# A change to a kernel

A Trainium2 kernel in raw Bass. Each change is traced through the code before it is run; then its result is given, and at the end why.

## The inputs

From the reference program:

~~~python
kernel_name = 'mk_gnn_preln_d4_gnn_r64_c1bc0d'
~~~

The reference program's inputs, by name, type and shape:

~~~text
x: float32 [100000, 128]
src: int32 [25000]
dst: int32 [25000]
edge_attr_128: float32 [25000, 128]
edge_type_9: int32 [25000]
L0_gnn_W_neigh1: float32 [128, 128]
L0_gnn_W_self1: float32 [128, 128]
L0_gnn_b_self1: float32 [128]
L0_gnn_W_neigh2: float32 [128, 128]
L0_gnn_W_self2: float32 [128, 128]
L0_gnn_b_self2: float32 [128]
L0_gnn_W_neigh3: float32 [128, 128]
L0_gnn_W_self3: float32 [128, 128]
L0_gnn_b_self3: float32 [128]
L1_gnn_W_O: float32 [128, 128]
L1_gnn_b_O: float32 [128]
L1_gnn_W_I: float32 [128, 128]
L1_gnn_b_I: float32 [128]
L1_gnn_W_S: float32 [128, 128]
L1_gnn_b_S: float32 [128]
L1_gnn_gamma: float32 [128]
L1_gnn_beta: float32 [128]
L2_gnn_W_msg: float32 [128, 128]
L2_gnn_b_msg: float32 [128]
L2_gnn_edge_embed: float32 [9, 128]
L2_gnn_W_ih: float32 [384, 128]
L2_gnn_W_hh: float32 [384, 128]
L2_gnn_b_ih: float32 [384]
L2_gnn_b_hh: float32 [384]
L3_gnn_W: float32 [128, 128]
L3_gnn_b: float32 [128]
~~~

## The kernel

This version passes the check below. Parts that the changes do not touch are left out, as marked.

~~~python
from contextlib import ExitStack
import concourse.bass as bass
from concourse import mybir
F32 = mybir.dt.float32
BF16 = mybir.dt.bfloat16
I32 = mybir.dt.int32
ALU = mybir.AluOpType
ACT = mybir.ActivationFunctionType
AX = mybir.AxisListType
D = 128
TILE = 4
ROWS = TILE * 128
EP = 125
EG = TILE * EP
# ... lines 15 to 17 left out
def sweep(eng, first, n, last, body, unroll=4, back=3, ahead=3, special=1):
# ... lines 19 to 23 left out
        for first, n, last, _, body in parts:
# ... lines 25 to 35 left out
def slot_value(g, s, slots=4):
# ... lines 37 to 39 left out
        self.nc, self.ctx, self.N, self.E = nc, ctx, N, E
    def sb(self, name, shape, dt=F32):
        return self.ctx.enter_context(self.nc.sbuf_tensor(name, shape, dt))
    def sem(self, name):
        return self.ctx.enter_context(self.nc.semaphore(name))
# ... lines 45 to 49 left out
def load_weights(nc, m, a):
# ... lines 51 to 77 left out
    raw = early.enter_context(nc.sbuf_tensor("weights_raw", [128, len(mats), D], F32))
# ... lines 79 to 102 left out
        def _(pool):
            nc.gpsimd.memset(m.ident[:], 0.0).then_inc(s_ms, 1)
            nc.gpsimd.memset(m.ones[:], 1.0).then_inc(s_ms, 1)
            nc.gpsimd.memset(m.col["eps"], LN_EPS).then_inc(s_ms, 1)
            nc.gpsimd.memset(m.minus_half[:], -0.5).then_inc(s_ms, 1)
            nc.gpsimd.iota(ids[:], [[0, 1]], base=0, channel_multiplier=1, allow_small_or_imprecise_dtypes=True).then_inc(s_ms, 1)
            pool.wait_ge(s_ms, 5)
            nc.gpsimd.affine_select(out=m.ident[:], in_=m.ident[:], compare_op=ALU.not_equal, fill=1.0, base=0,
                                    pattern=[[-1, 128]], channel_multiplier=1).then_inc(s_id, 1)
        @block.tensor
        def _(pe):
            pe.wait_ge(s_id, 1)
            pe.wait_ge(s_in, 16 * (len(mats) + len(cols) + 4))
            for k in range(len(mats)):
                if k >= 8:
                    pe.wait_ge(s_c, k - 7)
                nc.tensor.transpose(m.bank[k % 8][:, 0:128], raw[:, k, :], m.ident[:]).then_inc(s_t, 1)
# ... lines 120 to 132 left out
                    nc.vector.tensor_tensor(rest[k + 1][:], rest[k][:], piece[k][:], ALU.subtract).then_inc(s_b, 1)
    early.close()
class Phase:
    def __init__(self, m, name):
        self.m, self.name, self.stack, self.used = m, name, ExitStack(), []
    def sb(self, name, shape, dt=F32):
        return self.stack.enter_context(self.m.nc.sbuf_tensor(f"{self.name}_{name}", shape, dt))
    def slots(self, name, shape, dt=F32, count=4):
        return [self.sb(f"{name}_{k}", shape, dt) for k in range(count)]
    def sem(self, name):
        self.used.append(self.m.nc.alloc_semaphore(f"{self.name}_{name}"))
        return self.used[-1]
# ... lines 145 to 152 left out
class Flow:
# ... lines 154 to 162 left out
            self.wait(sem, g + 1)
# ... lines 164 to 171 stand in the diff
            eng.wait_ge(sems[v], per * len(range(v, n, 4)))
class DenseFirst:
    def __init__(self, nc, m, a, P, first_group, n):
        N = m.N
        x_dram = a["x"]
        sb, groups = P.sb, -(-N // ROWS)
        last_chunk = first_group + n == groups
        x = [sb(f"x{k}", [128, TILE, D]) for k in range(4)]
        xb = [sb(f"xb{k}", [128, TILE, D]) for k in range(4)]
# ... lines 181 to 193 left out
        s_x = P.sems("d1_x_in")
# ... lines 195 to 346 left out
                        last = nc.tensor.matmul(pG[:, j * D:(j + 1) * D], hT[q][:, j * 128:(j + 1) * 128], m.w["S"],
                                                start=True, stop=True)
# ... lines 349 to 363 left out
def beside(nc, m, a, P, chunk, sync=None, vector=None, gpsimd=None, tensor=None, sync_once=None, sync_end=None, vector_end=None,
           gpsimd_end=None):
# ... lines 366 to 372 left out
        def _(sp):
            if sync_once:
                sync_once(sp)
            sweeps(sp, dense.sync, sync)
            dense.stored(sp)
            if sync_end:
                sync_end(sp)
        @block.vector
        def _(dve):
            sweeps(dve, dense.vector, vector)
            if vector_end:
                vector_end(dve)
        @block.scalar
        def _(act):
            sweeps(act, dense.scalar, None)
        @block.gpsimd
        def _(pool):
            sweeps(pool, dense.gpsimd, gpsimd)
            if gpsimd_end:
                gpsimd_end(pool)
        @block.tensor
        def _(pe):
            sweeps(pe, dense.tensor, tensor)
def order_edges(nc, m, a):
    E = m.E
    T = E // EP
    n = T // TILE
    SPAN = E // EP
    PIECE = E // 5
# ... lines 402 to 409 stand in the diff
        b, blate = P.sb("borders", [EP - 1, 2], I32), P.sb("border_descents", [EP - 1, 1])
        total, flag = P.sb("descents_of_row", [EP, 1]), P.sb("unsorted", [1, 1], I32)
        s_d, s_v, s_t, s_c = P.sem("keys"), P.sem("dve"), P.sem("pe"), P.sem("copied")
        with nc.Block() as block:
            @block.sync
            def _(sp):
                sp.dma_start(d[:], a["dst"].rearrange("(p t) -> p t", p=EP)).then_inc(s_d, 16)
                sp.dma_start(b[:], a["dst"][SPAN - 1:SPAN - 1 + (EP - 1) * SPAN].rearrange("(p t) -> p t", t=SPAN)[:, 0:2]).then_inc(s_d, 16)
                for k in ("dst", "src", "edge_type_9"):
                    sp.dma_start(m.edge[k].rearrange("(p t) -> p t", p=EP), a[k].rearrange("(p t) -> p t", p=EP)).then_inc(s_c, 16)
# ... lines 420 to 425 stand in the diff
                dve.wait_ge(s_d, 32)
# ... lines 427 to 434 left out
            def _(pe):
                pe.wait_ge(s_v, 3)
                nc.tensor.matmul(m.bank[0][0:1, 0:1], total[:], m.ones[0:EP, 0:1], start=True, stop=False)
                nc.tensor.matmul(m.bank[0][0:1, 0:1], blate[:], m.ones[0:EP - 1, 0:1], start=False, stop=True).then_inc(s_t, 1)
        unsorted = nc.values_load(flag[0:1, 0:1], min_val=0, max_val=1)
        keys, less = P.sb("all_keys", [EP, E]), P.sb("less", [EP, PIECE])
# ... lines 441 to 445 left out
        idx = P.sb("idx", [EP, TILE], I32)
        word = {k: P.sb("words_" + k, [EP, TILE], I32) for k in tables}
        ea = P.sb("ea", [EP, TILE, D])
        s_l, s_r, s_k, s_p, s_q, s_a, s_e, s_o = (P.sem("r_" + k) for k in ("cols", "raw", "keys", "ones", "rank", "all", "ea", "out"))
        s_w = P.sem("r_words")
        with nc.Block() as block:
# ... lines 452 to 458 stand in the diff
                        if c:
                            sp.wait_ge(s_k, c)
# ... lines 461 to 514 left out
def edges_setup(nc, m, a):
    N, E = m.N, m.E
    T = E // EP
    TC = T // 2
# ... lines 519 to 521 left out
    m.T, m.TC = T, TC
    m.kext = m.sb("dst_keys", [128, T])
    m.inv_d = m.sb("inverse_degree_dst", [128, T])
    m.inv_s = m.sb("inverse_degree_src", [128, T])
# ... lines 526 to 528 left out
    m.csrc = m.sb("src_keys", [EP, T])
    m.ccorr = m.sb("edges_in_other_tiles", [EP, T])
    m.before = m.sb("before", [EP, TILE, EG])
# ... lines 532 to 536 left out
    m.i_dstf = m.sb("i_dstf", [EP, T], I32)
    m.i_tb = m.sb("i_tb", [EP, T], I32)
# ... lines 539 to 549 stand in the diff
    m.KS = nc.dram_tensor("keys_src", [T, EP], F32, kind="Internal").ap()
    m.KT = nc.dram_tensor("keys_type", [T, EP], F32, kind="Internal").ap()
    NODES = nc.dram_tensor("degree_and_position", [LOW * NH, 2], F32, kind="Internal").ap()
    keep = ExitStack()
    def sb(name, shape, dt=F32):
        return keep.enter_context(nc.sbuf_tensor("es_" + name, shape, dt))
# ... lines 556 to 568 left out
    ccorr, before = m.ccorr, m.before
    csrc = m.csrc
    total = sb("total", [EP, T])
    t1, t2, t3 = (sb(k, [EP, T]) for k in ("t1", "t2", "t3"))
    posf, epos = sb("posf", [EP, T]), sb("epos", [EP, T])
# ... lines 574 to 585 left out
    s_p, s_v, s_t, s_st = m.sem("es_pool"), m.sem("es_dve"), m.sem("es_pe"), m.sem("es_out")
# ... lines 587 to 590 left out
    with nc.Block() as block:
        @block.sync
        def _(sp):
# ... lines 594 to 602 left out
            for c in range(2):
                for k, table in ((0, m.KD), (1, m.KS), (2, m.KT)):
                    sp.dma_start(table[c * TC:(c + 1) * TC, :], rf[k][c][:]).then_inc(s_st, 16)
            sp.wait_ge(s_st, 16 * 6)
        @block.gpsimd
# ... lines 608 to 615 stand in the diff
            nc.gpsimd.memset(m.kext[:], -5.0).then_inc(s_p, 1)
            nc.gpsimd.memset(m.inv_d[:], 0.0).then_inc(s_p, 1)
            nc.gpsimd.memset(m.ind[:], 0.0).then_inc(s_p, 1)
            pool.wait_ge(s_p, 9)
            for c in range(TILE):
                nc.gpsimd.affine_select(out=before[:, c, :], in_=before[:, c, :], compare_op=ALU.is_gt, fill=0.0,
                                        base=c * EP, pattern=[[-1, EG]], channel_multiplier=1).then_inc(s_p, 1)
# ... lines 623 to 777 left out
        beside(nc, m, a, P, 0, gpsimd=store_positions, gpsimd_end=lambda pool: finish(pool, s_pg, n, 64), sync_once=fill,
               sync_end=lambda sp: sp.wait_ge(s_ext, 16 * 3))
    with Phase(m, "lookup") as P:
        s_i2, s_lk, s_cp, s_f = P.sem("idx"), P.sems("got"), P.sem("copied"), P.sem("table_rows")
# ... lines 782 to 805 left out
        beside(nc, m, a, P, 1, vector=copy, vector_end=table_rows, gpsimd=look_up)
# ... lines 807 to 813 left out
def scatter(nc, pool, f, index, idx, s_idx, i, u, table, rows, landed, add=False):
# ... lines 815 to 822 left out
def value_tiles(m, i):
    return m.VT[bass.ds(i * TILE * 128, TILE * 128), :].rearrange("(c p) f -> p c f", p=128)
# ... lines 825 to 828 left out
        last = nc.tensor.matmul(m.bank[7][:, bass.ds((i * TILE + c) * 2, 2)], V[0:EP, c, :],
                                m.ind[0:EP, bass.ds(i * TILE + c, 1), :].rearrange("p a k -> p (a k)"),
                                start=True, stop=True, skip_group_check=True)
    return last
def share_segments(nc, m, name):
    TC, T = m.TC, m.T
# ... lines 835 to 838 left out
        s_hl, s_t, s_x, s_m, s_r, s_out = (P.sem(k) for k in ("hl", "turned", "rows", "summed", "shared", "out"))
# ... lines 840 to 866 left out
            def _(sp):
                table = m.VT.rearrange("(t p) f -> t p f", p=128)
                for k in range(2):
                    for c in range(2):
                        sp.wait_ge(s_r, 2 * k + c + 1)
                        sp.dma_start(table[c * TC:(c + 1) * TC, EP + k, :], R[k][c][:]).then_inc(s_out, 16)
                sp.wait_ge(s_out, 64)
class Norm:
    def __init__(self, nc, m, P, tiles, name="ln"):
# ... lines 876 to 882 left out
    def stats(self, dve, f, i, v, rows, np_=EP):
# ... lines 884 to 891 left out
    def root(self, f, i, v, np_=EP):
# ... lines 893 to 895 left out
    def finish(self, f, i, v, np_=EP):
# ... lines 897 to 902 left out
    def relu(self, out, rows, v, first=0, np_=EP):
# ... lines 904 to 908 left out
def edges_start(nc, m, a):
# ... lines 910 to 922 stand in the diff
        s_is, s_id, s_gs, s_gd = P.sem("idx_s"), P.sem("idx_d"), P.sems("got_src"), P.sems("got_dst")
        s_xo, s_vo, s_ho, s_1o, s_2o = (P.sems(k) for k in ("xd_out", "v_out", "hd_out", "a1_out", "a2_out"))
        s_h, s_T, s_hsT, s_hdT, s_hl = (P.sem(k) for k in ("h", "T", "hsT", "hdT", "firstlast"))
        s_m1, s_a1T, s_m2, s_a2T, s_b1, s_a1, s_b2, s_a2 = (P.sem(k) for k in ("m1", "a1T", "m2", "a2T", "b1", "a1", "b2", "a2"))
        bS, bD, b1, b2, r1, r2 = m.bank[0:6]
        with nc.Block() as block:
            @block.gpsimd
            def _(pool):
                def body(i, u, has):
                    f = Flow(pool, has, m)
                    f.after(s_h, i - 4)
                    f.landed(s_xo, i - 4, u)
                    gather(nc, pool, f, m.i_src, idx_s, s_is, i, u, a["x"], xs, s_gs)
                    gather(nc, pool, f, m.i_dst, idx_d, s_id, i, u, a["x"], xd, s_gd)
                sweep(pool, 0, n, n - 1, body, back=4, ahead=0, special=0)
            @block.sync
            def _(sp):
                def load(f, i, u):
                    if f.has(i - 4):
# ... lines 942 to 960 stand in the diff
                        sp.dma_start(turned(m.HDa, i - 2), hdT[v][:]).then_inc(s_ho[v], 16)
# ... lines 962 to 972 stand in the diff
                sp.dma_start(m.inv_d[EP + 1:EP + 2, :], m.inv_d[EP - 1:EP, :]).then_inc(s_ext, 16)
                sp.wait_ge(s_ext, 32)
                for sems in (s_xo, s_vo, s_ho, s_1o, s_2o):
                    finish(sp, sems, n)
            @block.vector
            def _(dve):
                def body(i, u, has):
# ... lines 980 to 986 left out
                    if has(i):
# ... lines 988 to 991 left out
# ... lines 992 to 1000 stand in the diff
                        f.after(s_T, i - 2)
                        f.landed(s_ho, i - 6, v)
# ... lines 1003 to 1084 left out
                sweep(pe, 0, n, n + 4, body, back=6, ahead=0, special=0)
# ... lines 1086 to 1095 stand in the diff
    for c in range(TILE):
# ... lines 1097 to 1118 stand in the diff
            @block.sync
            def _(sp):
                def load(f, i, u):
                    sum_loads(sp, m, f, i, u, V, krow, s_V, s_k, s_sel, s_agg)
                    f.after(s_m, i - 4)
                    sp.dma_start(h[u][:], turned(H_in, i)).then_inc(s_h[u], 16)
                def body(i, u, has):
# ... lines 1126 to 1128 left out
                    if has(i - 3):
                        v = (u - 3) % 4
# ... lines 1131 to 1137 stand in the diff
            @block.vector
# ... lines 1139 to 1185 left out
                sweep(pe, 0, n, n + 1, body, back=4, ahead=0, special=0)
# ... lines 1187 to 1193 stand in the diff
                f = Flow(pool, has, m)
                f.landed(s_vo, i - 4, u)
# ... lines 1196 to 1198 left out
        def sync(sp):
            def body(i, u, has):
                if has(i - 1):
# ... lines 1202 to 1208 stand in the diff
                if has(i - 1):
                    f = Flow(pe, has)
                    f.landed(s_g, i - 1, u - 1, 64)
                    first_last_sums(nc, m, V[(u - 1) % 4], i - 1).then_inc(s_hl, 1)
            return 1, n, n, 0, body
        beside(nc, m, a, P, chunk, sync=sync, gpsimd=gpsimd, tensor=tensor, sync_end=lambda sp: finish(sp, s_vo, n))
    share_segments(nc, m, f"G{k}_shared")
# ... lines 1216 to 1224 stand in the diff
        s_V, s_k, s_h, s_x, s_ho, s_To, s_sc = (P.sems(x) for x in ("V", "k", "h", "x", "h1_out", "h1T_out", "x1_out"))
        s_sel, s_agg, s_ac, s_m, s_xb, s_x1, s_h1, s_T, s_hT, s_i = \
            (P.sem(x) for x in ("sel", "agg", "aggcopy", "m", "xb", "x1", "h1", "T", "h1T", "idx"))
        with nc.Block() as block:
            @block.sync
            def _(sp):
                def load(f, i, u):
                    sum_loads(sp, m, f, i, u, V, krow, s_V, s_k, s_sel, s_agg)
# ... lines 1233 to 1246 stand in the diff
                        sp.dma_start(turned(m.HDb, i - 5), h1T[v][:]).then_inc(s_To[v], 16)
# ... lines 1248 to 1329 left out
                sweep(pe, 0, n, n + 3, body, back=6, ahead=0, special=0)
# ... lines 1331 to 1337 stand in the diff
        with nc.Block() as block:
            @block.gpsimd
            def _(pool):
                def body(i, u, has):
                    f = Flow(pool, has, m)
                    f.after(s_h, i - 4)
                    gather(nc, pool, f, m.i_src2, idx, s_i, i, u, m.XH, x, s_g)
                sweep(pool, 0, n, n - 1, body, back=4, ahead=0, special=0)
            @block.sync
# ... lines 1347 to 1353 stand in the diff
                        load(f, i + 3, (u + 3) % 4)
# ... lines 1355 to 1361 stand in the diff
            @block.vector
# ... lines 1363 to 1391 left out
            def _(pe):
                def body(i, u, has):
                    f = Flow(pe, has)
                    f.after(s_v, i)
                    first_last_sums(nc, m, V[u], i).then_inc(s_hl, 1)
                sweep(pe, 0, n, n - 1, body, back=4, ahead=0, special=0)
    share_segments(nc, m, "G3_shared")
# ... lines 1399 to 1405 stand in the diff
        s_sel, s_agg, s_ac, s_m, s_g, s_i = (P.sem(x) for x in ("sel", "agg", "aggcopy", "m", "g", "idx"))
        with nc.Block() as block:
            @block.sync
            def _(sp):
                def body(i, u, has):
                    f = Flow(sp, has)
                    sum_loads(sp, m, f, i, u, V, krow, s_V, s_k, s_sel, s_agg)
                    f.after(s_m, i - 4)
                    sp.dma_start(h[u][:], turned(m.HDb, i)).then_inc(s_h[u], 16)
                sweep(sp, 0, n, n - 1, body, back=4, ahead=0, special=0)
            @block.gpsimd
            def _(pool):
                def body(i, u, has):
                    f = Flow(pool, has, m)
                    f.after(s_g, i)
                    f.landed(s_sc, i - 4, u, 64)
                    scatter(nc, pool, f, m.i_dst2f1, idx, s_i, i, u, m.XH, g, s_sc)
                sweep(pool, 0, n, n - 1, body, back=4, ahead=0, special=0)
                finish(pool, s_sc, n, 64)
# ... lines 1425 to 1437 left out
            def _(act):
                def body(i, u, has):
                    f = Flow(act, has)
                    f.after(s_m, i)
                    f.landed(s_sc, i - 4, u, 64)
                    nc.scalar.activation(g[u][:], m.bank[2 + u % 2][0:EP, :].rearrange("p (c f) -> p c f", c=TILE), ACT.Copy,
                                         scale=1.0 / 3.0).then_inc(s_g, 1)
                sweep(act, 0, n, n - 1, body, back=4, ahead=0, special=0)
            @block.tensor
            def _(pe):
                def body(i, u, has):
# ... lines 1449 to 1452 left out
                    if has(i - 1):
# ... lines 1454 to 1457 left out
                        for c in range(TILE):
                            cs, o = slice(c * EP, (c + 1) * EP), m.bank[2 + v % 2][0:EP, c * D:(c + 1) * D]
                            nc.tensor.matmul(o, h[v][:, cs], m.w["S"], start=True, stop=False)
                            last = nc.tensor.matmul(o, agg[v][:, cs], m.w["O"], start=False, stop=True)
                        last.then_inc(s_m, 1)
                sweep(pe, 0, n, n, body, back=4, ahead=0, special=0)
# ... lines 1464 to 1474 stand in the diff
        s_v, s_eq, s_m, s_sT, s_w, s_o, s_i = (P.sem(x) for x in ("val", "eq", "m", "sumT", "w", "o", "idx"))
        with nc.Block() as block:
            @block.sync
            def _(sp):
# ... lines 1479 to 1490 stand in the diff
                def body(i, u, has):
                    f = Flow(dve, has)
                    f.landed(s_k, i, u)
# ... lines 1494 to 1500 stand in the diff
                        f.landed(s_e, i, u)
                        f.after(s_m, i - 4)
                        nc.vector.tensor_tensor(val[u][:], r[u][:], ea[u][:], ALU.subtract).then_inc(s_v, 1)
# ... lines 1504 to 1549 left out
            def _(pool):
                def body(i, u, has):
                    f = Flow(pool, has, m)
                    f.after(s_o, i)
                    f.landed(s_sc, i - 4, u, 64)
                    scatter(nc, pool, f, index, idx, s_i, i, u, table, out, s_sc, add=True)
                sweep(pool, 0, n, n - 1, body, back=4, ahead=0, special=0)
                finish(pool, s_sc, n, 64)
def batch_norm(nc, m, a):
    N = m.N
# ... lines 1560 to 1570 left out
            def _(sp):
                def body(i, u, has):
                    f = Flow(sp, has)
                    f.after(s_T, i - 4)
                    rows, q = rows_of(i)
                    sp.dma_start(g[u][0:q], rows).then_inc(s_in[u], 16)
                sweep(sp, 0, n, n - 1, body, back=4, ahead=0, special=1)
# ... lines 1578 to 1618 left out
            def _(act):
                act.wait_ge(s_v, 1)
                nc.scalar.activation(c[:, 0:1], mv[:, 1:2], ACT.Sqrt, bias=m.col["eps"]).then_inc(s_a, 1)
def messages(nc, m, a):
# ... lines 1623 to 1629 stand in the diff
            (P.sem(k) for k in ("idx", "t", "x2", "h", "T", "hT", "m", "onehot", "v", "firstlast"))
        s_g, s_ty, s_vo = (P.sems(k) for k in ("got", "types", "v_out"))
        rows = lambda r: r[0:EP, :].unsqueeze(1).to_broadcast([EP, TILE, D])
        with nc.Block() as block:
            @block.gpsimd
            def _(pool):
                def body(i, u, has):
                    f = Flow(pool, has, m)
                    f.after(s_x2, i - 4)
                    gather(nc, pool, f, m.i_src, idx, s_i, i, u, m.XG, x, s_g)
                sweep(pool, 0, n, n - 1, body, back=4, ahead=0, special=0)
            @block.sync
            def _(sp):
                def load(f, i, u):
                    f.after(s_one, i - 4)
                    keys = m.KT.rearrange("t p -> (t p)")[bass.ds(i * EG, EG)].rearrange("(a n) -> a n", a=1)
                    sp.dma_start(trow[u][:], keys.to_broadcast([3 * TYPES, EG])).then_inc(s_ty[u], 16)
                def body(i, u, has):
                    f = Flow(sp, has)
                    if has(i + 3):
# ... lines 1650 to 1656 stand in the diff
# ... lines 1657 to 1723 left out
def gru(nc, m, a, sparse):
    N = m.N
    np_, W = (EP, EG) if sparse else (128, ROWS)
    n = m.T // TILE if sparse else -(-N // ROWS)
    span = W // TILE
    with Phase(m, "B5" if sparse else "P3") as P:
# ... lines 1730 to 1736 stand in the diff
        rs, nb = P.slots("rs", [np_, TILE]), P.slots("nb", [np_, TILE])
        s_x, s_o = P.sems("x_in"), P.sems("out")
# ... lines 1739 to 1741 left out
        bR, bZ, bN = (m.bank[2:3], m.bank[3:4], m.bank[4:5]) if sparse else (m.bank[2:4], m.bank[4:6], m.bank[6:8])
# ... lines 1743 to 1749 stand in the diff
            s_V, s_k = P.sems("V"), P.sems("k")
            s_sel, s_agg, s_ac, s_i = (P.sem(k) for k in ("sel", "agg", "aggcopy", "idx"))
        rows = lambda w: w[0:np_, :].unsqueeze(1).to_broadcast([np_, TILE, D])
        def base_of(g):
            return min(g * ROWS, N - ROWS) if isinstance(g, int) else g * ROWS
        special = 0 if sparse else 1
        per = 64 if sparse else 16
        with nc.Block() as block:
            @block.sync
            def _(sp):
                def load(f, i, u):
                    if sparse:
                        sum_loads(sp, m, f, i, u % 4, V, krow, s_V, s_k, s_sel, s_agg)
                    else:
                        f.after(s["x2"], i - 4)
                        sp.dma_start(x[u % 4][:], m.XG[bass.ds(base_of(i), ROWS), :].rearrange("(p j) f -> p j f", j=TILE))\
                          .then_inc(s_x[u % 4], 16)
                def body(i, u, has):
# ... lines 1768 to 1770 left out
                    if has(i - 8):
# ... lines 1772 to 1778 stand in the diff
                                         out[v][lo:128]).then_inc(s_o[v], 16)
# ... lines 1780 to 1800 left out
                            nc.gpsimd.tensor_tensor(xb[v % 2][:], x[v][:, :, 0:D], rows(m.Brow), ALU.add).then_inc(s["xb"], 1)
# ... lines 1802 to 1824 left out
                            nc.vector.tensor_tensor(xb[v % 2][:], x[v][:, :, 0:D], rows(m.Brow), ALU.add).then_inc(s["xb"], 1)
# ... lines 1826 to 1828 left out
                        nc.vector.tensor_tensor(x2[u][:], t[v % 2][:], xb[v % 2][:], ALU.add).then_inc(s["x2"], 1)
# ... lines 1830 to 1940 left out
# ... lines 1941 to 1947 stand in the diff
        s_x, s_lo, s_sc = (P.sems(k) for k in ("x", "l_out", "x3_out"))
        with nc.Block() as block:
            @block.gpsimd
            def _(pool):
                def body(i, u, has):
                    f = Flow(pool, has, m)
                    f.landed(s_x, i, u)
                    scatter(nc, pool, f, m.i_dstf, idx, s_i, i, u, m.out, x, s_sc)
                sweep(pool, 0, n, n - 1, body, back=4, ahead=0, special=0)
                finish(pool, s_sc, n, 64)
            @block.sync
            def _(sp):
# ... lines 1960 to 1973 stand in the diff
# ... lines 1974 to 2025 left out
def network(nc, m, a):
    with ExitStack() as ctx:
        m.ctx = ctx
        m.bank = [ctx.enter_context(nc.psum_tensor(f"bank{k}", [128, 512], F32)) for k in range(8)]
# ... lines 2030 to 2032 left out
# ... lines 2033 to 2041 stand in the diff
# ... lines 2042 to 2049 left out
def kernel(**inputs):
# ... lines 2051 to 2059 left out
    N, E = arrays["x"].shape[0], arrays["src"].shape[0]
# ... lines 2061 to 2065 left out
~~~

## The check

Each version is built for the chip and then run in the instruction-level simulator with its race detector on. The run must end, and the outputs must be finite and agree with the reference within bounds. A version can fail by a data race, a semaphore race, a deadlock, NaN or inf, wrong values, a read of memory that it has not written, or a refusal by the build. The simulator fills memory that was never written with NaN and refuses most reads of bytes that still belong to an earlier tile. The race detector takes semaphore waits and drains, with what follows from them, as order. Queue order serves between TensorE's matmuls and transposes, except in the row-tile case below; on another engine it does not order a compute instruction's write after an earlier compute instruction's read, whatever the distance. It also counts as data races, when nothing orders them, two engines on one PSUM bank and 32-partition quadrant, reads included; two matmuls from different row tiles of one tiling mode into one bank and quadrant; and two Pool instructions in which different Q7 cores both read or both write the same 16 partitions, the cores being counted from each operand's start partition. A wait on an engine's compute instruction covers its earlier compute instructions. Most reads of SBUF or PSUM bytes last written under another tensor's name are refused, padding included.

## Change 1, to the kernel above

~~~diff
--- before.py
+++ after.py
@@ -164,8 +164,14 @@
     def landed(self, sems, g, v, per=16):
         if self.has(g):
             self.wait(sems[v % 4], (g - v % 4) * (per // 4) + per)
+def edge_slots(P, *names):
+    whole = [P.slots(name, [128, TILE, D]) for name in names]
+    return [x for w in whole for x in (w, [t[0:EP] for t in w])]
 def edge_rows(table, i):
-    return table[bass.ds(i * EG, EG), :].rearrange("(c p) f -> p c f", p=EP)
+    return table[bass.ds(i * ROWS, ROWS), :].rearrange("(c p) f -> p c f", p=128)
+def attr_rows(m, i):
+    rows = m.edge["ea"][bass.ds(i * EG, EG), :]
+    return bass.AP(rows.tensor, rows.offset, [[D, 128], [EP * D, TILE], [1, D]])
 def finish(eng, sems, n, per=16):
     for v in range(4):
         if len(range(v, n, 4)):
@@ -402,8 +408,8 @@
     COPIES = 10
     tables = {k: nc.dram_tensor("sorted_" + k, [E, 1], I32, kind="Internal").ap() for k in ("dst", "src", "edge_type_9")}
     m.edge = {k: t.rearrange("e o -> (e o)") for k, t in tables.items()}
-    m.edge["ea"] = nc.dram_tensor("sorted_edge_attr", [E, D], F32, kind="Internal").ap()
-    m.ea_copied = 16 * COPIES
+    m.edge["ea"] = nc.dram_tensor("sorted_edge_attr", [E + 128 - EP, D], F32, kind="Internal").ap()
+    m.ea_copied = 16 * (COPIES + 1)
     m.s_ea = m.nc.alloc_semaphore("edge_attr_copied")
     with Phase(m, "order") as P:
         d, late = P.sb("keys", [EP, SPAN], I32), P.sb("descents", [EP, SPAN])
@@ -420,6 +426,7 @@
                 for k in range(COPIES):
                     r = slice(k * E // COPIES, (k + 1) * E // COPIES)
                     sp.dma_start(m.edge["ea"][r, :], a["edge_attr_128"][r, :]).then_inc(m.s_ea, 16)
+                sp.dma_start(m.edge["ea"][E:, :], a["edge_attr_128"][0:128 - EP, :]).then_inc(m.s_ea, 16)
                 sp.wait_ge(s_c, 48)
             @block.vector
             def _(dve):
@@ -452,7 +459,7 @@
             @block.sync
             def _(sp):
                 with sp.If(unsorted > 0):
-                    sp.wait_ge(m.s_ea, 16 * COPIES)
+                    sp.wait_ge(m.s_ea, m.ea_copied)
                     for k in tables:
                         sp.dma_start(cols[k][:], a[k].rearrange("(p t) -> p t", p=EP)).then_inc(s_l, 16)
                     for c in range(5):
@@ -539,11 +546,11 @@
     m.i_src2f1 = m.sb("i_src2f1", [EP, T], I32)
     m.i_srcf = m.sb("i_srcf", [EP, T], I32)
     m.VT = nc.dram_tensor("values", [T * 128, D], F32, kind="Internal").ap()
-    m.XD = nc.dram_tensor("x_of_dst", [E, D], F32, kind="Internal").ap()
-    m.H1 = nc.dram_tensor("h1_of_dst", [E, D], F32, kind="Internal").ap()
-    m.LT = nc.dram_tensor("leaving_values", [E, D], F32, kind="Internal").ap()
-    m.TB1 = nc.dram_tensor("layer1_rows", [2 * E, D], F32, kind="Internal").ap()
-    m.TB2 = nc.dram_tensor("layer2_rows", [2 * E, D], F32, kind="Internal").ap()
+    m.XD = nc.dram_tensor("x_of_dst", [T * 128, D], F32, kind="Internal").ap()
+    m.H1 = nc.dram_tensor("h1_of_dst", [T * 128, D], F32, kind="Internal").ap()
+    m.LT = nc.dram_tensor("leaving_values", [T * 128, D], F32, kind="Internal").ap()
+    m.TB1 = nc.dram_tensor("layer1_rows", [2 * T * 128, D], F32, kind="Internal").ap()
+    m.TB2 = nc.dram_tensor("layer2_rows", [2 * T * 128, D], F32, kind="Internal").ap()
     m.HDa = nc.dram_tensor("hidden_a", [T // TILE * 128, EG], F32, kind="Internal").ap()
     m.HDb = nc.dram_tensor("hidden_b", [T // TILE * 128, EG], F32, kind="Internal").ap()
     m.KD = nc.dram_tensor("keys_dst", [T, EP], F32, kind="Internal").ap()
@@ -608,8 +615,8 @@
         def _(pool):
             nc.gpsimd.memset(ri[3][0][0:1, :], -1).then_inc(s_p, 1)
             nc.gpsimd.memset(nodes[:], -1.0).then_inc(s_ms, 1)
-            nc.gpsimd.iota(posf[:], [[EP, T]], base=0, channel_multiplier=1, allow_small_or_imprecise_dtypes=True).then_inc(s_p, 1)
-            nc.gpsimd.iota(epos[:], [[EP, T]], base=E, channel_multiplier=1, allow_small_or_imprecise_dtypes=True).then_inc(s_p, 1)
+            nc.gpsimd.iota(posf[:], [[128, T]], base=0, channel_multiplier=1, allow_small_or_imprecise_dtypes=True).then_inc(s_p, 1)
+            nc.gpsimd.iota(epos[:], [[128, T]], base=T * 128, channel_multiplier=1, allow_small_or_imprecise_dtypes=True).then_inc(s_p, 1)
             nc.gpsimd.iota(io_lo[:], [[1, LOW]], base=0, channel_multiplier=0, allow_small_or_imprecise_dtypes=True).then_inc(s_p, 1)
             nc.gpsimd.iota(io_hi[:], [[1, NH]], base=0, channel_multiplier=0, allow_small_or_imprecise_dtypes=True).then_inc(s_p, 1)
             nc.gpsimd.memset(before[:], 1.0).then_inc(s_p, 1)
@@ -910,13 +917,13 @@
     n, E = m.T // TILE, m.E
     with Phase(m, "A") as P:
         idx_s, idx_d = P.slots("idx_s", [EP, TILE], I32), P.slots("idx_d", [EP, TILE], I32)
-        xs, xd = P.slots("x_src", [EP, TILE, D]), P.slots("x_dst", [EP, TILE, D])
-        hs, hd = P.slots("h_src", [EP, TILE, D]), P.slots("h_dst", [EP, TILE, D])
+        xs, hd = P.slots("x_src", [EP, TILE, D]), P.slots("h_dst", [EP, TILE, D])
+        xd_whole, xd, hs_whole, hs = edge_slots(P, "x_dst", "h_src")
         hsT, hdT = P.slots("h_srcT", [128, EG]), P.slots("h_dstT", [128, EG])
         a1T, a2T = P.slots("a1T", [128, EG]), P.slots("a2T", [128, EG])
-        a1, a2 = P.slots("a1", [EP, TILE, D]), P.slots("a2", [EP, TILE, D])
+        a1_whole, a1, a2_whole, a2 = edge_slots(P, "a1", "a2")
         ln = Norm(nc, m, P, 2 * TILE)
-        krow, srow, hits = P.slots("krow", [EP, EG]), P.slots("srow", [EP, EG]), P.sb("hits", [EP, TILE, EG])
+        krow, srow, hits = P.slots("krow", [128, EG]), P.slots("srow", [128, EG]), P.sb("hits", [EP, TILE, EG])
         khits = P.sb("khits", [EP, EG])
         within, seen, total, t2, t3 = (P.sb(k, [EP, m.T]) for k in ("within", "seen", "total", "t2", "t3"))
         s_kr, s_sr, s_c, s_fin, s_ext = P.sems("krow"), P.sems("srow"), P.sem("counts"), P.sem("finish"), P.sem("ext")
@@ -942,19 +949,19 @@
                         f.wait(s_c, (i - 3) * 2 * TILE)
                     kd = m.KD.rearrange("t p -> (t p)")[bass.ds(i * EG, EG)].rearrange("(a n) -> a n", a=1)
                     ks = m.KS.rearrange("t p -> (t p)")[bass.ds(i * EG, EG)].rearrange("(a n) -> a n", a=1)
-                    sp.dma_start(krow[u][:], kd.to_broadcast([EP, EG])).then_inc(s_kr[u], 16)
-                    sp.dma_start(srow[u][:], ks.to_broadcast([EP, EG])).then_inc(s_sr[u], 16)
+                    sp.dma_start(krow[u][:], kd.to_broadcast([128, EG])).then_inc(s_kr[u], 16)
+                    sp.dma_start(srow[u][:], ks.to_broadcast([128, EG])).then_inc(s_sr[u], 16)
                 def body(i, u, has):
                     f = Flow(sp, has)
                     if has(i + 3):
                         load(f, i + 3, (u + 3) % 4)
                     if has(i):
                         f.landed(s_gd, i, u, 64)
-                        sp.dma_start(edge_rows(m.XD, i), xd[u][:]).then_inc(s_xo[u], 16)
+                        sp.dma_start(edge_rows(m.XD, i), xd_whole[u][:]).then_inc(s_xo[u], 16)
                     if has(i - 1):
                         v = (u - 1) % 4
                         f.after(s_h, i - 1)
-                        sp.dma_start(value_tiles(m, i - 1)[0:EP], hs[v][:]).then_inc(s_vo[v], 16)
+                        sp.dma_start(value_tiles(m, i - 1), hs_whole[v][:]).then_inc(s_vo[v], 16)
                     if has(i - 2):
                         v = (u - 2) % 4
                         f.after(s_hdT, i - 2)
@@ -962,11 +969,11 @@
                     if has(i - 4):
                         v = u
                         f.after(s_a1, i - 4)
-                        sp.dma_start(edge_rows(m.TB1[E:2 * E, :], i - 4), a1[v][:]).then_inc(s_1o[v], 16)
+                        sp.dma_start(edge_rows(m.TB1[m.T * 128:2 * m.T * 128, :], i - 4), a1_whole[v][:]).then_inc(s_1o[v], 16)
                     if has(i - 5):
                         v = (u - 5) % 4
                         f.after(s_a2, i - 5)
-                        sp.dma_start(edge_rows(m.TB2[E:2 * E, :], i - 5), a2[v][:]).then_inc(s_2o[v], 16)
+                        sp.dma_start(edge_rows(m.TB2[m.T * 128:2 * m.T * 128, :], i - 5), a2_whole[v][:]).then_inc(s_2o[v], 16)
                 sweep(sp, -3, n, n + 4, body, back=5, ahead=3, special=0)
                 sp.wait_ge(s_fin, 6)
                 sp.dma_start(m.inv_d[EP:EP + 1, :], m.inv_d[0:1, :]).then_inc(s_ext, 16)
@@ -992,9 +999,9 @@
                         for c in range(TILE):
                             t = bass.ds(i * TILE + c, 1)
                             cs, e = slice(c * EP, (c + 1) * EP), (c + 1) * EP
-                            nc.vector.tensor_scalar(khits[:, cs], krow[u][:, cs], m.kext[0:EP, t], None, ALU.is_equal, ALU.add,
+                            nc.vector.tensor_scalar(khits[:, cs], krow[u][0:EP, cs], m.kext[0:EP, t], None, ALU.is_equal, ALU.add,
                                                     accum_out=within[:, t]).then_inc(s_c, 1)
-                            nc.vector.scalar_tensor_tensor(hits[:, c, 0:e], srow[u][:, 0:e], m.csrc[:, t], m.before[:, c, 0:e],
+                            nc.vector.scalar_tensor_tensor(hits[:, c, 0:e], srow[u][0:EP, 0:e], m.csrc[:, t], m.before[:, c, 0:e],
                                                            ALU.is_equal, ALU.mult, accum_out=seen[:, t]).then_inc(s_c, 1)
                     if has(i - 2):
                         v = (u - 2) % 4
@@ -1086,10 +1093,10 @@
     share_segments(nc, m, "A_shared")
 def sum_loads(sp, m, f, i, u, V, krow, s_V, s_k, s_sel, s_agg):
     f.after(s_agg, i - 4)
-    sp.dma_start(V[u][:], value_tiles(m, i)[0:EP + 2]).then_inc(s_V[u], 16)
+    sp.dma_start(V[u][:], value_tiles(m, i)).then_inc(s_V[u], 16)
     f.after(s_sel, i - 4)
     keys = m.KD.rearrange("t p -> (t p)")[bass.ds(i * EG, EG)].rearrange("(a n) -> a n", a=1)
-    sp.dma_start(krow[u][:], keys.to_broadcast([EP + 2, EG])).then_inc(s_k[u], 16)
+    sp.dma_start(krow[u][:], keys.to_broadcast([128, EG])).then_inc(s_k[u], 16)
 def selectors(nc, m, f, i, u, krow, S, s_k, s_sel, s_agg, mean=True):
     f.landed(s_k, i, u)
     f.after(s_agg, i - 4)
@@ -1097,22 +1104,23 @@
         t = bass.ds(i * TILE + c, 1)
         cs = slice(c * EP, (c + 1) * EP)
         if mean:
-            last = nc.vector.tensor_scalar(S[u][:, cs], krow[u][:, cs], m.kext[0:EP + 2, t], m.inv_d[0:EP + 2, t], ALU.is_equal, ALU.mult)
+            last = nc.vector.tensor_scalar(S[u][:, cs], krow[u][0:EP + 2, cs], m.kext[0:EP + 2, t], m.inv_d[0:EP + 2, t], ALU.is_equal, ALU.mult)
         else:
-            last = nc.vector.tensor_scalar(S[u][:, cs], krow[u][:, cs], m.kext[0:EP + 2, t], None, ALU.is_equal)
+            last = nc.vector.tensor_scalar(S[u][:, cs], krow[u][0:EP + 2, cs], m.kext[0:EP + 2, t], None, ALU.is_equal)
     last.then_inc(s_sel, 1)
 def add_up(nc, m, f, i, u, V, S, bank, s_V, s_sel, s_agg):
     f.landed(s_V, i, u)
     f.after(s_sel, i)
     for c in range(TILE):
         cs = slice(c * EP, (c + 1) * EP)
-        last = nc.tensor.matmul(bank[:, cs], V[u][:, c, :], S[u][:, cs], start=True, stop=True)
+        last = nc.tensor.matmul(bank[:, cs], V[u][0:EP + 2, c, :], S[u][:, cs], start=True, stop=True)
     last.then_inc(s_agg, 1)
 def layer(nc, m, k, H_in, H_out, table):
     n = m.T // TILE
     with Phase(m, f"B{k}") as P:
-        V, krow, S = P.slots("V", [EP + 2, TILE, D]), P.slots("krow", [EP + 2, EG]), P.slots("S", [EP + 2, EG])
-        h, agg, o, rows = P.slots("h", [128, EG]), P.slots("agg", [128, EG]), P.slots("o", [128, EG]), P.slots("rows", [EP, TILE, D])
+        V, krow, S = P.slots("V", [128, TILE, D]), P.slots("krow", [128, EG]), P.slots("S", [EP + 2, EG])
+        h, agg, o = P.slots("h", [128, EG]), P.slots("agg", [128, EG]), P.slots("o", [128, EG])
+        rows_whole, rows = edge_slots(P, "rows")
         s_V, s_k, s_h, s_oo, s_ro = (P.sems(x) for x in ("V", "k", "h", "o_out", "rows_out"))
         s_sel, s_agg, s_ac, s_m, s_o, s_T, s_r = (P.sem(x) for x in ("sel", "agg", "aggcopy", "m", "o", "T", "r"))
         with nc.Block() as block:
@@ -1131,7 +1139,7 @@
                         f.after(s_o, i - 3)
                         sp.dma_start(turned(H_out, i - 3), o[v][:]).then_inc(s_oo[v], 16)
                         f.after(s_r, i - 3)
-                        sp.dma_start(edge_rows(table, i - 3), rows[v][:]).then_inc(s_ro[v], 16)
+                        sp.dma_start(edge_rows(table, i - 3), rows_whole[v][:]).then_inc(s_ro[v], 16)
                 sweep(sp, -3, n, n + 2, body, back=4, ahead=3, special=0)
                 finish(sp, s_oo, n)
                 finish(sp, s_ro, n)
@@ -1187,7 +1195,8 @@
 def take(nc, m, a, k, table, chunk):
     n = m.T // TILE
     with Phase(m, f"G{k}") as P:
-        idx, V = P.slots("idx", [EP, TILE], I32), P.slots("V", [EP, TILE, D])
+        idx = P.slots("idx", [EP, TILE], I32)
+        V_whole, V = edge_slots(P, "V")
         s_i, s_g, s_vo, s_hl = P.sem("idx"), P.sems("got"), P.sems("v_out"), P.sem("firstlast")
         def gpsimd(pool):
             def body(i, u, has):
@@ -1202,7 +1211,7 @@
                     f = Flow(sp, has)
                     v = (u - 1) % 4
                     f.landed(s_g, i - 1, v, 64)
-                    sp.dma_start(value_tiles(m, i - 1)[0:EP], V[v][:]).then_inc(s_vo[v], 16)
+                    sp.dma_start(value_tiles(m, i - 1), V_whole[v][:]).then_inc(s_vo[v], 16)
             return 1, n, n, 0, body
         def tensor(pe):
             def body(i, u, has):
@@ -1216,9 +1225,10 @@
 def third_layer(nc, m, a):
     n = m.T // TILE
     with Phase(m, "B3") as P:
-        V, krow, S = P.slots("V", [EP + 2, TILE, D]), P.slots("krow", [EP + 2, EG]), P.slots("S", [EP + 2, EG])
+        V, krow, S = P.slots("V", [128, TILE, D]), P.slots("krow", [128, EG]), P.slots("S", [EP + 2, EG])
         h, agg = P.slots("h", [128, EG]), P.slots("agg", [128, EG])
-        xd, xb, x1, h1 = (P.slots(x, [EP, TILE, D]) for x in ("xd", "xb", "x1", "h1"))
+        xb, x1 = (P.slots(x, [EP, TILE, D]) for x in ("xb", "x1"))
+        xd_whole, xd, h1_whole, h1 = edge_slots(P, "xd", "h1")
         h1T = P.slots("h1T", [128, EG])
         idx = P.slots("idx", [EP, TILE], I32)
         ln = Norm(nc, m, P, TILE)
@@ -1233,14 +1243,14 @@
                     f.after(s_m, i - 4)
                     sp.dma_start(h[u][:], turned(m.HDa, i)).then_inc(s_h[u], 16)
                     f.after(s_xb, i - 4)
-                    sp.dma_start(xd[u][:], edge_rows(m.XD, i)).then_inc(s_x[u], 16)
+                    sp.dma_start(xd_whole[u][:], edge_rows(m.XD, i)).then_inc(s_x[u], 16)
                 def body(i, u, has):
                     f = Flow(sp, has)
                     if has(i + 3):
                         load(f, i + 3, (u + 3) % 4)
                     if has(i - 4):
                         f.after(s_h1, i - 4)
-                        sp.dma_start(edge_rows(m.H1, i - 4), h1[u][:]).then_inc(s_ho[u], 16)
+                        sp.dma_start(edge_rows(m.H1, i - 4), h1_whole[u][:]).then_inc(s_ho[u], 16)
                     if has(i - 5):
                         v = (u - 5) % 4
                         f.after(s_hT, i - 5)
@@ -1331,7 +1341,8 @@
 def incoming(nc, m, a):
     n = m.T // TILE
     with Phase(m, "G3") as P:
-        idx, x, h, V, ea = P.slots("idx", [EP, TILE], I32), *(P.slots(k, [EP, TILE, D]) for k in ("x", "h", "V", "ea"))
+        idx, x, h = P.slots("idx", [EP, TILE], I32), *(P.slots(k, [EP, TILE, D]) for k in ("x", "h"))
+        V_whole, V, ea_whole, ea = edge_slots(P, "V", "ea")
         ln = Norm(nc, m, P, TILE)
         s_i, s_h, s_v, s_hl = (P.sem(k) for k in ("idx", "h", "v", "firstlast"))
         s_g, s_e, s_vo = (P.sems(k) for k in ("got", "ea", "v_out"))
@@ -1347,7 +1358,7 @@
             def _(sp):
                 def load(f, i, u):
                     f.after(s_v, i - 4)
-                    sp.dma_start(ea[u][:], edge_rows(m.edge["ea"], i)).then_inc(s_e[u], 16)
+                    sp.dma_start(ea_whole[u][:], attr_rows(m, i)).then_inc(s_e[u], 16)
                 def body(i, u, has):
                     f = Flow(sp, has)
                     if has(i + 3):
@@ -1355,7 +1366,7 @@
                     if has(i - 3):
                         v = (u - 3) % 4
                         f.after(s_v, i - 3)
-                        sp.dma_start(value_tiles(m, i - 3)[0:EP], V[v][:]).then_inc(s_vo[v], 16)
+                        sp.dma_start(value_tiles(m, i - 3), V_whole[v][:]).then_inc(s_vo[v], 16)
                 sp.wait_ge(m.s_ea, m.ea_copied)
                 sweep(sp, -3, n, n + 2, body, back=4, ahead=3, special=0)
                 finish(sp, s_vo, n)
@@ -1399,7 +1410,7 @@
 def outgoing_self(nc, m, a):
     n = m.T // TILE
     with Phase(m, "B4") as P:
-        V, krow, S = P.slots("V", [EP + 2, TILE, D]), P.slots("krow", [EP + 2, EG]), P.slots("S", [EP + 2, EG])
+        V, krow, S = P.slots("V", [128, TILE, D]), P.slots("krow", [128, EG]), P.slots("S", [EP + 2, EG])
         h, agg, g = P.slots("h", [128, EG]), P.slots("agg", [128, EG]), P.slots("g", [EP, TILE, D])
         idx = P.slots("idx", [EP, TILE], I32)
         s_V, s_k, s_h, s_sc = (P.sems(x) for x in ("V", "k", "h", "g_out"))
@@ -1464,11 +1475,11 @@
 def add_to_src(nc, m, name, load, table, index, weight=None):
     n = m.T // TILE
     with Phase(m, name) as P:
-        r = P.slots("r", [EP, TILE, D])
-        ea = P.slots("ea", [EP, TILE, D]) if weight else None
+        r_whole, r = edge_slots(P, "r")
+        ea_whole, ea = edge_slots(P, "ea") if weight else (None, None)
         val = P.slots("val", [EP, TILE, D]) if weight else r
         out = P.slots("out", [EP, TILE, D])
-        krow, eq = P.slots("srow", [EP, EG]), P.slots("eq", [EP, TILE, EG])
+        krow, eq = P.slots("srow", [128, EG]), P.slots("eq", [EP, TILE, EG])
         sumT = P.slots("sumT", [128, EG])
         idx = P.slots("idx", [EP, TILE], I32)
         s_l, s_e, s_k, s_sc = (P.sems(x) for x in ("r", "ea", "k", "out"))
@@ -1479,12 +1490,12 @@
                 def body(i, u, has):
                     f = Flow(sp, has)
                     f.after(s_v if weight else s_m, i - 4)
-                    sp.dma_start(r[u][:], edge_rows(load, i)).then_inc(s_l[u], 16)
+                    sp.dma_start(r_whole[u][:], edge_rows(load, i)).then_inc(s_l[u], 16)
                     if weight:
-                        sp.dma_start(ea[u][:], edge_rows(m.edge["ea"], i)).then_inc(s_e[u], 16)
+                        sp.dma_start(ea_whole[u][:], attr_rows(m, i)).then_inc(s_e[u], 16)
                     Flow(sp, has, m).after(s_eq, i - 4)
                     keys = m.KS.rearrange("t p -> (t p)")[bass.ds(i * EG, EG)].rearrange("(a n) -> a n", a=1)
-                    sp.dma_start(krow[u][:], keys.to_broadcast([EP, EG])).then_inc(s_k[u], 16)
+                    sp.dma_start(krow[u][:], keys.to_broadcast([128, EG])).then_inc(s_k[u], 16)
                 sweep(sp, 0, n, n - 1, body, back=4, ahead=0, special=0)
             @block.vector
             def _(dve):
@@ -1494,7 +1505,7 @@
                     f.after(s_m, i - 4)
                     for c in range(TILE):
                         t = bass.ds(i * TILE + c, 1)
-                        last = nc.vector.tensor_scalar(eq[u][:, c, :], krow[u][:], m.csrc[:, t], m.inv_s[0:EP, t], ALU.is_equal, ALU.mult)
+                        last = nc.vector.tensor_scalar(eq[u][:, c, :], krow[u][0:EP], m.csrc[:, t], m.inv_s[0:EP, t], ALU.is_equal, ALU.mult)
                     last.then_inc(s_eq, 1)
                     if weight:
                         f.landed(s_l, i, u)
@@ -1623,7 +1634,8 @@
     n = m.T // TILE
     with Phase(m, "G4") as P:
         idx, x = P.slots("idx", [EP, TILE], I32), P.slots("x", [EP, TILE, 2 * D])
-        t, t2, x2, h, V = (P.slots(k, [EP, TILE, D]) for k in ("t", "t2", "x2", "h", "V"))
+        t, t2, x2, h = (P.slots(k, [EP, TILE, D]) for k in ("t", "t2", "x2", "h"))
+        V_whole, V = edge_slots(P, "V")
         hT, trow, one = P.slots("hT", [128, EG]), P.slots("types", [3 * TYPES, EG]), P.slots("onehot", [3 * TYPES, EG], BF16)
         ln = Norm(nc, m, P, TILE)
         s_i, s_t, s_x2, s_h, s_T, s_hT, s_m, s_one, s_v, s_hl = \
@@ -1650,7 +1662,7 @@
                         load(f, i + 3, (u + 3) % 4)
                     if has(i - 4):
                         f.after(s_v, i - 4)
-                        sp.dma_start(value_tiles(m, i - 4)[0:EP], V[u][:]).then_inc(s_vo[u], 16)
+                        sp.dma_start(value_tiles(m, i - 4), V_whole[u][:]).then_inc(s_vo[u], 16)
                 sweep(sp, -3, n, n + 3, body, back=4, ahead=3, special=0)
                 finish(sp, s_vo, n)
             @block.vector
@@ -1730,7 +1742,8 @@
         x = P.slots("x", [np_, TILE, 2 * D])
         xb, t, h = (P.slots(k, [np_, TILE, D], count=2) for k in ("xb", "gA", "h"))
         x2 = P.slots("x2", [np_, TILE, D], count=8)
-        out = P.slots("out", [np_, TILE, D])
+        out_whole = P.slots("out", [128, TILE, D])
+        out = [o[0:np_] for o in out_whole]
         hT, r, z, rn, nT, dT, q, hn = (P.slots(k, [128, W], count=4 if k in ("hT", "z", "n") else 2)
                                        for k in ("hT", "r", "z", "rn", "n", "d", "q", "hnew"))
         st, mv, ve = P.slots("st", [np_, TILE, 6]), P.slots("mv", [np_, TILE, 2]), P.slots("ve", [np_, TILE])
@@ -1743,7 +1756,7 @@
         bI, bA = m.bank[5:7]
         B = len(bR)
         if sparse:
-            V, krow, S = (P.slots("V", [EP + 2, TILE, D]), P.slots("krow", [EP + 2, EG]), P.slots("S", [EP + 2, EG]))
+            V, krow, S = (P.slots("V", [128, TILE, D]), P.slots("krow", [128, EG]), P.slots("S", [EP + 2, EG]))
             agg, idx = P.slots("agg", [128, EG]), P.slots("idx", [EP, TILE], I32)
             hnm = P.slots("rnm", [128, W], count=2)
             s["t2"] = P.sem("t2")
@@ -1772,7 +1785,7 @@
                         v = u % 4
                         f.after(s["fin"], i - 8)
                         if sparse:
-                            sp.dma_start(edge_rows(m.XD, i - 8), out[v][:]).then_inc(s_o[v], 16)
+                            sp.dma_start(edge_rows(m.XD, i - 8), out_whole[v][:]).then_inc(s_o[v], 16)
                         else:
                             lo = ((n - 1) * ROWS - (N - ROWS)) // TILE if isinstance(i, int) and i - 8 == n - 1 else 0
                             sp.dma_start(m.out[bass.ds(base_of(i - 8) + lo * TILE, ROWS - lo * TILE), :].rearrange("(p j) f -> p j f", j=TILE),
@@ -1941,7 +1954,8 @@
 def leaving(nc, m, a):
     n = m.T // TILE
     with Phase(m, "O1") as P:
-        idx, x, h, L = P.slots("idx", [EP, TILE], I32), *(P.slots(k, [EP, TILE, D]) for k in ("x", "h", "L"))
+        idx, h = P.slots("idx", [EP, TILE], I32), P.slots("h", [EP, TILE, D])
+        x_whole, x, L_whole, L = edge_slots(P, "x", "L")
         hT = P.slots("hT", [128, EG])
         ln = Norm(nc, m, P, TILE)
         s_i, s_h, s_T, s_hT, s_m, s_l = (P.sem(k) for k in ("idx", "h", "T", "hT", "m", "l"))
@@ -1960,14 +1974,14 @@
                 def load(f, i, u):
                     f.after(s_h, i - 4)
                     f.landed(s_sc, i - 4, u, 64)
-                    sp.dma_start(x[u][:], edge_rows(m.XD, i)).then_inc(s_x[u], 16)
+                    sp.dma_start(x_whole[u][:], edge_rows(m.XD, i)).then_inc(s_x[u], 16)
                 def body(i, u, has):
                     f = Flow(sp, has)
                     if has(i + 3):
                         load(f, i + 3, (u + 3) % 4)
                     if has(i - 4):
                         f.after(s_l, i - 4)
-                        sp.dma_start(edge_rows(m.LT, i - 4), L[u][:]).then_inc(s_lo[u], 16)
+                        sp.dma_start(edge_rows(m.LT, i - 4), L_whole[u][:]).then_inc(s_lo[u], 16)
                 sweep(sp, -3, n, n + 3, body, back=4, ahead=3, special=0)
                 finish(sp, s_lo, n)
             @block.vector
@@ -2033,9 +2047,9 @@
         order_edges(nc, m, a)
         edges_setup(nc, m, a)
         edges_start(nc, m, a)
-        layer(nc, m, 1, m.HDa, m.HDb, m.TB1[0:m.E, :])
+        layer(nc, m, 1, m.HDa, m.HDb, m.TB1[0:m.T * 128, :])
         take(nc, m, a, 1, m.TB1, 2)
-        layer(nc, m, 2, m.HDb, m.HDa, m.TB2[0:m.E, :])
+        layer(nc, m, 2, m.HDb, m.HDa, m.TB2[0:m.T * 128, :])
         take(nc, m, a, 2, m.TB2, 3)
         third_layer(nc, m, a)
         incoming(nc, m, a)
~~~

### Trace

1. Hunks in order.
- `edge_slots` allocates `[128, TILE, D]` slots and also returns their `t[0:EP]` views. `edge_rows` steps 128 rows per tile (i*512) instead of 125. `attr_rows` is new: a hand-built DRAM AP.
- `order_edges`: `sorted_edge_attr` has E+3 rows, with one more DMA on `m.s_ea` and `ea_copied` = 176.
- `edges_setup`: XD, H1, LT, TB1, TB2 grow to T*128 or 2*T*128 rows. The `posf`/`epos` iotas step 128, `epos` with base T*128.
- `edges_start`: `x_dst`, `h_src`, `a1`, `a2` become whole slots; krow and srow have 128 rows; the stores use whole slots; the compare reads `[0:EP]`.
- `sum_loads`, `selectors`, `add_up`: V and krow have 128 rows, and reads use `0:EP + 2`.
- `layer`, `take`, `third_layer`, `incoming`, `messages`, `gru`, `leaving`: whole stores. `add_to_src`: whole loads. `network`: TB1/TB2 are sliced at T*128.

2. `attr_rows` bounds. The AP is `[[D, 128], [EP * D, TILE], [1, D]]` at row i*500. The largest row for group i is i*500 + 3*125 + 127 = i*500 + 502. In the last group i*500 = E-500, so the largest row is E+2. The tensor has E + 128 - 125 = E+3 rows, so the last legal row is E+2. In bounds. Neighbouring tiles overlap by three rows, but this is a source, and a source may repeat.

3. Who writes rows E..E+2? `sp.dma_start(m.edge["ea"][E:, :], a["edge_attr_128"][0:128 - EP, :])` moves 3 rows into 3 rows. The semaphore reaches 16*11 = 176, and both printed waits use `m.ea_copied` = 176. In the unsorted branch the wait comes before the work of that branch. It covers the tail.

4. Table sizes. `edge_rows(m.XD, i)` covers rows i*512 to i*512+511. The last group ends at T/4*512 = T*128, the new size. The a1 store uses `m.TB1[m.T * 128:2 * m.T * 128, :]`, and `layer` gets `m.TB1[0:m.T * 128, :]`. Both agree.

5. Positions. For edge p of tile t, `posf` = 128t + p and `epos` = T*128 + 128t + p. In `edge_rows` with `(c p) f -> p c f`, p=128, tile 4i+c and partition p land on row (4i+c)*128 + p. They match. The lines that turn these into indices (within 623 to 777 and 782 to 805) are left out, so no more can be said of them. The values stay far below 2^24, where fp32 is exact.

6. Key rows. `krow[u][:]` is filled by `kd.to_broadcast([128, EG])`, all 128 rows, under its own name; the compares take `krow[u][0:EP, cs]` or `[0:EP + 2]`. The shapes agree with `m.kext[0:EP, t]`, and both start at partition 0. Slots of 125 and 128 partitions take the same bytes per partition, since allocation reserves all partitions; no space question arises.

7. The first whole store, in phase A. `xd_whole, xd, hs_whole, hs = edge_slots(P, "x_dst", "h_src")` creates eight tensors and writes nothing: its two lines are a slot list and a view list. `xd[k]` is `t[0:EP]`, partitions 0..124. The writer is `gather(nc, pool, f, m.i_dst, idx_d, s_id, i, u, a["x"], xd, s_gd)`, which is handed the view. The body of `gather` is left out, but it receives only a 125-partition view with `[EP, TILE]` indices, so it cannot reach partitions 125..127.

8. The reader is `sp.dma_start(edge_rows(m.XD, i), xd_whole[u][:])`. At i = 0, u = 0, after `f.landed(s_gd, 0, 0, 64)`, it reads partitions 0..127, with 4*128*4 = 2048 bytes in each. Who wrote partitions 125, 126 and 127 of `A_x_dst_0`? No printed line does: no memset and no load targets `xd_whole`. The diff adds no initialisation anywhere, and every line that mentions `xd_whole` in phase A is new and thus printed: the allocation and this store. The left-out lines are unchanged and can name only `xd`, now the view. The semaphore wait is right but covers only the gathered rows.

9. Could an earlier owner of those bytes make them legal? Phase A reuses space released by earlier phases, for example by the dense `x{k}` slots, which are `[128, ...]` tensors. If such a tensor covered partitions 125..127 there, the bytes were last written under another name, and the read is refused. If only 125-row tensors lay there, the bytes were never written and hold NaN. Either case is a bad read. Slots 1, 2 and 3 repeat it at i = 1, 2, 3. In a middle trip, i = 4 with slot 0, the gather rewrites only 0..124 again; the last group is the same.

10. Would the data matter downstream? XD rows 128t+125..127 are reloaded to `xd_whole` in `third_layer`, and the arithmetic uses the `[0:EP]` view. The garbage would not reach an output; the finding is therefore about the read itself and not about wrong values.

11. The same pattern recurs elsewhere. `hs_whole[v][:]` goes to `value_tiles(m, i - 1)` with `hs` as the 125-row view; `a1_whole` and `a2_whole` likewise. So do `rows_whole` in `layer`, `V_whole` in `take`, `incoming` and `messages`, `h1_whole` in `third_layer`, `L_whole` in `leaving`, and `out_whole` when `np_` = 125. By contrast, `ea_whole`, `r_whole`, O1's `x_whole` and B3's `xd_whole` are filled whole by a load and are sound in SBUF.

12. Is there a DRAM race between the whole value store and `share_segments`, which writes rows `EP + k`? The stores now also write rows 125..127 of each tile. Phase A's sync program ends with `finish(sp, sems, n)` for `s_vo`, and `take` with `finish(sp, s_vo, n)`; the share phase follows after its block. The shared rows overwrite the padding later. Row 127 is loaded by `sum_loads`, but `V[u][0:EP + 2, c, :]` stops at partition 126, and S also has 127 rows. Ordered, and shape-legal.

13. Added waits and counts. No wait was removed, and each whole store keeps one increment of 16 on its old semaphore. The only new increment, on `m.s_ea`, is counted. No hang follows from the diff.

14. Weighing. The index layout, DRAM bounds, semaphore counts and operand shapes hold in the printed lines. The fault is the store of three partitions that nothing fills. It depends on no schedule and is met first at the `xd_whole[0]` store in phase A, before the `h_src` store of that phase. The forecast is a refused read of memory unwritten or still under an earlier tensor's name. NaN as such is less likely to be the first report.

Verdict before the run: it reads memory that it has not written, or goes out of bounds (chance of passing: 4 in 100).

### Result

The version read memory that it had not written, or went out of bounds.

~~~text
RuntimeError: Attempt to read data for sbuf tensor A_x_dst_0 (id: 229) accessed memory that's partially uninitialized
~~~

## Trying a fix

Steps 7 and 8 found this fault: `A_x_dst_0` is slot 0 of `xd_whole`, stored whole while partitions 125 to 127 are unwritten. Step 11 lists its siblings, including `out_whole`. The repair must write each slot's padding once, before its phase's main block, so whole stores can stay.

~~~diff
--- before.py
+++ after.py
@@ -165,6 +165,15 @@
         if self.has(g):
             self.wait(sems[v % 4], (g - v % 4) * (per // 4) + per)
+def clear_slots(P, name, slots):
+    nc, s_clear = P.m.nc, P.sem("clear_" + name)
+    with nc.Block() as block:
+        @block.gpsimd
+        def _(pool):
+            for t in slots:
+                nc.gpsimd.memset(t[:], 0.0).then_inc(s_clear, 1)
+            pool.wait_ge(s_clear, len(slots))
 def edge_slots(P, *names):
     whole = [P.slots(name, [128, TILE, D]) for name in names]
+    clear_slots(P, names[0], [t for w in whole for t in w])
     return [x for w in whole for x in (w, [t[0:EP] for t in w])]
 def edge_rows(table, i):
@@ -1745,4 +1754,6 @@
         out_whole = P.slots("out", [128, TILE, D])
         out = [o[0:np_] for o in out_whole]
+        if sparse:
+            clear_slots(P, "out", out_whole)
         hT, r, z, rn, nT, dT, q, hn = (P.slots(k, [128, W], count=4 if k in ("hT", "z", "n") else 2)
                                        for k in ("hT", "r", "z", "rn", "n", "d", "q", "hnew"))
~~~

Each slot is written on all 128 partitions under its own name, and later writes reach only the first 125, so the padding stays zero. The memsets are counted by a semaphore that Pool awaits before the block ends. SBUF use is unchanged; each call adds one semaphore. The risks are the order between blocks, on which the kernel already seems to rely, and a later fault in `attr_rows` or in left-out index lines that the first one hid. Chance of passing: 77 in 100.

The patched version passed the check.

The run confirms that the named store passes and that no later fault stops the check; the patched version was not run on a chip. The patch cures the fault and keeps every whole store. It clears more than needed: the forecast's "later writes reach only the first 125" is false for `ea_whole`, `r_whole`, O1's `x_whole` and B3's `xd_whole`, which loads fill whole. The gru hunk was not tested alone.

## Why change 1 failed

The deciding rule comes from the check and the message: SBUF bytes that a DMA reads must have been written, under the name of the tensor it reads. The kernel before the change stored `xd[u][:]` from a slot allocated with 125 partitions, so no padding was read.

By the printed code the store that the message names would not harm a chip's results: its stray values land in padding rows of `XD`, whose 128-row reloads are used through `[0:EP]` views. Not run on a chip.

The trace in hindsight. The forecast was right, and steps 7 and 8 decided it. Recounted: 128 - 125 = 3 unfilled partitions, 4*128*4 = 2048 bytes each, 16*11 = 176 on `m.s_ea`, largest `attr_rows` row E+2 in a tensor of E+3 rows.

Step 7 takes the gather's reach from its arguments, as its body is left out; step 5 leaves the index lines open. Step 9 left open whether the bytes were unwritten or held another tensor's data; the message says uninitialized. The further whole stores of step 11 stand in the patched version too, their slots now cleared through `edge_slots`, with a separate `clear_slots` call for the gru slots. Their failure was not run.

To carry over. When a store is widened from a 125-partition view to the whole 128-partition slot, find for each slot who writes the extra partitions before the first store. A semaphore wait on the producer of the view says nothing about them.
